# A change to a kernel

A Trainium2 kernel in raw Bass for eight cores. Each change is traced through the code before it is run; then its result is given, and at the end why.

## The inputs

From the reference program:

~~~python
kernel_name = 'mk_hybrid_d1_jaxref_r8_c9af60'
~~~

The reference program's inputs, by name, type and shape, before any split over the cores:

~~~text
L0_attn_a_hidden_states: float32 [8, 256, 128]
L0_attn_a_in_proj_w: float32 [512, 128]
L0_attn_a_conv_w: float32 [256, 1, 4]
L0_attn_a_conv_b: float32 [256]
L0_attn_a_A_log: float32 [4]
L0_attn_a_dt_w: float32 [4, 256]
L0_attn_a_dt_b: float32 [4]
L0_attn_a_B_w: float32 [256, 256]
L0_attn_a_C_w: float32 [256, 256]
L0_attn_a_D: float32 [4]
L0_attn_a_ln_w: float32 [256]
L0_attn_a_ln_b: float32 [256]
L0_attn_a_out_proj_w: float32 [128, 256]
L0_attn_b_W_DQ: float32 [64, 8]
L0_attn_b_W_UQ: float32 [8, 64]
L0_attn_b_W_DKV: float32 [128, 8]
L0_attn_b_W_UKV: float32 [16, 128]
L0_attn_b_W_QR: float32 [64, 8]
L0_attn_b_W_KR: float32 [64, 8]
L0_attn_b_W_O: float32 [8, 8]
L0_attn_b_q_norm_w: float32 [8]
L0_attn_b_k_norm_w: float32 [8]
L0_ffn_shared_w1: float32 [512, 128]
L0_ffn_shared_w2: float32 [128, 512]
L0_ffn_experts_w1: float32 [8, 512, 128]
L0_ffn_experts_w2: float32 [8, 128, 512]
L0_ffn_gate_w: float32 [8, 128]
~~~

## The kernel

This version passes the check below. Parts that the changes do not touch are left out, as marked.

~~~python
from contextlib import ExitStack
import numpy as np
import concourse.bass as bass
from concourse import mybir
F32 = mybir.dt.float32
F32R = mybir.dt.float32r
BF16 = mybir.dt.bfloat16
U32 = mybir.dt.uint32
I32 = mybir.dt.int32
ALU = mybir.AluOpType
ACT = mybir.ActivationFunctionType
AX = mybir.AxisListType
CORES = 8
P = 128
LN_EPS = 1e-5
RMS_EPS = 1.1920929e-07
MASKED = -1e30
def hybrid_kernel(nc, x, front_w, mamba_w, moe_w, latent_w, low_w, w_o_t, out):
    C, D = x.shape[1], x.shape[2]
    T = C * P
# ... lines 21 to 26 stand in the diff
    H = 16
    HD = D // H
    HG = 4
    NG = H // HG
    TILES = NG * C
    NSEC = 4
# ... lines 33 to 37 left out
    assert C == 2 and D == P and HALF == T and NE == 8
    with ExitStack() as ctx:
        def sb(name, shape, dt=F32, stack=ctx):
            return stack.enter_context(nc.sbuf_tensor(name, shape, dt))
        def sem(name):
            return ctx.enter_context(nc.semaphore(name))
        PS = ctx.enter_context(nc.psum_tensor("PS", [P, 8, 512], F32))
        X = sb("X", [P, C, D])
        ident = sb("ident", [P, 2 * P])
# ... lines 47 to 49 left out
        xn = sb("xn", [P, C, D])
# ... lines 51 to 62 left out
        latent_s = sb("latent_s", [P, 3 * HD])
        low_s = sb("low_s", [64, 4 * HD])
        w_o_s = sb("w_o_s", [HD, HD])
# ... lines 66 to 70 left out
        conv_w_s = field(front_s, KI * TAPS).rearrange("p (k t) -> p k t", k=KI)
        conv_b_s = field(front_s, KI)
        skip_s = field(front_s, KI)
        at[0] = 0
        dt_w_s = field(mamba_s, KI * NH).rearrange("p (k h) -> p k h", k=KI)
        bc_s = field(mamba_s, 2 * KI * DI)
        w_out_s = field(mamba_s, KI * D).rearrange("p (k n) -> p k n", k=KI)
        gate_w_s = field(mamba_s, NE)
        a_log_s, dt_b_s = (field(mamba_s, NH) for _ in range(2))
        ln_ws_s, ln_bs_s = (field(mamba_s, KI) for _ in range(2))
        qn_s, kn_s = (field(mamba_s, HD) for _ in range(2))
        small = sb("small", [HD, NSEC * HD])
        av = sb("av", [HD, HD])
        rep8 = sb("rep8", [HD, H, HD])
        wa_rep = sb("wa_rep", [P, NSEC * HD])
        w_all = sb("w_all", [P, NSEC, HG, HD])
# ... lines 87 to 105 left out
        mamba = ExitStack()
        raw = sb("raw", [P, 1 + NE, 2, HID], stack=mamba)
        xn_t = sb("xn_t", [P, TAPS - 1 + T], stack=mamba)
        w_tap = sb("w_tap", [P, TAPS, P], stack=mamba)
        conv_o = sb("conv_o", [P, T], stack=mamba)
        xs_t = sb("xs_t", [P, KI, T], stack=mamba)
# ... lines 112 to 122 stand in the diff
        dec = sb("dec", [P, NH, DEC], stack=mamba)
        mix = sb("mix", [P, NH, DEC], stack=mamba)
        yst = sb("yst", [P, C, 6], stack=mamba)
        ymv = sb("ymv", [P, C, 2], stack=mamba)
        ylg = sb("ylg", [P, C], stack=mamba)
        yrs = sb("yrs", [P, C], stack=mamba)
        gated = sb("gated", [P, C, DI], stack=mamba)
        g_t = sb("g_t", [P, C, DI], stack=mamba)
        mamba.close()
# ... lines 132 to 151 left out
        s_x = sem("s_x"); s_front = sem("s_front"); s_mw = sem("s_mw"); s_aw = sem("s_aw"); s_out = sem("s_out")
        s_raw = [sem(f"s_raw{k}") for k in range(1 + NE)]
        s_hi_a = sem("s_hi_a"); s_w_lo = sem("s_w_lo")
        s_const = sem("s_const"); s_ident = sem("s_ident"); s_rep = sem("s_rep"); s_head_in = sem("s_head_in")
        s_mv = sem("s_mv"); s_ln_lg = sem("s_ln_lg"); s_rs = sem("s_rs"); s_xn = sem("s_xn")
        s_stats = sem("s_stats"); s_x1 = sem("s_x1")
        s_zero = sem("s_zero"); s_xn_ps = sem("s_xn_ps"); s_xnt_a = sem("s_xnt_a"); s_xnt_d = sem("s_xnt_d")
        s_xc_ps = sem("s_xc_ps"); s_z_ps = sem("s_z_ps");
# ... lines 160 to 168 stand in the diff
        s_ob_ps = sem("s_ob_ps"); s_gated = sem("s_gated"); s_gt_ps = sem("s_gt_ps"); s_gt = sem("s_gt"); s_gt_d = sem("s_gt_d"); s_o_ps = sem("s_o_ps")
        s_ss = sem("s_ss"); s_sslg = sem("s_sslg"); s_rr = sem("s_rr")
        def pair(name):
            return [sem(f"{name}{m}") for m in range(2)]
        m_xt_ps = sem("m_xt_ps"); m_xh = pair("m_xh"); m_xl = sem("m_xl"); m_xt = pair("m_xt")
        m_lg_ps = sem("m_lg_ps"); m_lg = pair("m_lg"); m_gap = pair("m_gap"); m_th = pair("m_th")
        m_gates = pair("m_gates"); m_gates_ps = sem("m_gates_ps"); m_gates_t = pair("m_gates_t")
# ... lines 176 to 178 left out
        s_aw_ps = sem("s_aw_ps"); s_small = sem("s_small"); s_qrow = sem("s_qrow"); s_small2 = sem("s_small2")
        s_wrep = sem("s_wrep"); s_wall = sem("s_wall"); s_rowk = sem("s_rowk"); s_pads = sem("s_pads")
        s_xa_ps = sem("s_xa_ps"); s_xat = sem("s_xat"); s_qkvm_ps = sem("s_qkvm_ps"); s_sq = sem("s_sq"); s_kw = sem("s_kw")
        s_v = sem("s_v"); s_k2 = sem("s_k2"); s_q1 = sem("s_q1"); s_qhi = sem("s_qhi")
        s_qlo = sem("s_qlo"); s_khi = sem("s_khi"); s_klo = sem("s_klo"); s_kt_ps = sem("s_kt_ps"); s_qt_ps = sem("s_qt_ps")
        s_qt = sem("s_qt"); s_kz_a = sem("s_kz_a"); s_kz_d = sem("s_kz_d"); s_kt = sem("s_kt"); s_kz_p = sem("s_kz_p")
        s_seen = sem("s_seen"); s_m_ps = sem("s_m_ps"); s_max = sem("s_max")
        s_nm = sem("s_nm"); s_q2_ps = sem("s_q2_ps"); s_q2 = sem("s_q2"); s_e_ps = sem("s_e_ps"); s_exp = sem("s_exp")
        s_pv = sem("s_pv"); s_ot = sem("s_ot"); s_ot_d = sem("s_ot_d");
        s_ox = sem("s_ox"); s_or = sem("s_or"); s_div = sem("s_div")
        block = ctx.enter_context(nc.Block())
        EARLY = 4
        def rows(c):
            return slice(c * P, (c + 1) * P)
# ... lines 193 to 198 left out
        def chunks(n):
            return [slice(0, 2 * T)] if n < UNITS - 1 else [slice(0, T), slice(T, 2 * T)]
        def whole(n, cols):
            return PS[:, n % RING, cols] if n < UNITS - 1 else h_last[:, cols]
# ... lines 203 to 211 stand in the diff
        picked = picks[:, 32:32 + C * NE].rearrange("p (c e) -> p c e", c=C)
        ln_rs = [PS[:, 3 - c, 511:512] for c in range(C)]
        turned = PS[:, 6:6 + C, 0:P]
        def projected(bank, n):
            return PS[:, bank:bank + n, :].rearrange("p i (c n) -> p (i c) n", c=C)[:, :, 0:NSEC * HG * HD]
# ... lines 217 to 223 left out
        def wide(t, b, n):
            return part(t, b).rearrange("p t j e -> p (t j) e").unsqueeze(2).broadcast_to((P, TILES // 2 * HG, n, HD))
        @block.sync
        def _(sp):
            sp.dma_start(X[0:P // 2, :, :], x[0:P // 2]).then_inc(s_x, 16)
            sp.dma_start(front_s[0:P // 2, :], front_w[0:P // 2]).then_inc(s_front, 16)
            for dst, src in ((latent_s, latent_w), (low_s, low_w), (w_o_s, w_o_t)):
                sp.dma_start(dst[:, :], src).then_inc(s_aw, 16)
            sp.dma_start(mamba_s[:, :], mamba_w).then_inc(s_mw, 16)
            for k in range(1 + NE):
                sp.dma_start(raw[:, k, :, :], moe_w[k]).then_inc(s_raw[k], 16)
            for m in range(2):
# ... lines 236 to 238 left out
                for i, (e0, e1) in enumerate(((0, 2), (2, NE))):
                    sp.dma_start(gates_b[:, e0:e1, :].rearrange("p e t -> p (e t)"),
                                 gates_d[m][C * e0:C * e1, :].rearrange("(o j) p -> o (j p)", o=1)
                                 .broadcast_to((P, (e1 - e0) * T))).then_inc(m_gb[i][m], 16)
            sp.wait_ge(m_res[1], 1)
            sp.dma_start(out[:, 0, :], X[:, 0, :]).then_inc(s_out, 16)
            sp.wait_ge(s_out, 16 * C)
        @block.gpsimd
        def _(pool):
            def take_low(k, part):
                pool.wait_ge(s_hi_a, 2 * k + part + 1)
                pool.tensor_tensor(w_lo[:, k, part, :], raw[:, k, part, :], w_hi[:, k, part, :].bitcast(F32),
                                   ALU.subtract).then_inc(s_w_lo, 1)
            def constants():
                pool.memset(ident[:, :], 0.0).then_inc(s_const, 1)
                pool.wait_ge(s_const, 1)
                pool.affine_select(out=ident[:, 0:P], in_=ident[:, 0:P], compare_op=ALU.not_equal, fill=1.0,
# ... lines 256 to 258 left out
                pool.tensor_copy(rep8[:, :, :], ident[0:HD, 0:HD].unsqueeze(1).broadcast_to((HD, H, HD))).then_inc(s_rep, 1)
# ... lines 260 to 266 left out
                pool.tensor_tensor(head_in[:, :], head_of[:, 0:2 * HG], head_of[:, 2 * HG:H], ALU.add).then_inc(s_head_in, 1)
                pool.wait_ge(s_head_in, 1)
                pool.tensor_tensor(head_in[:, 0:HG], head_in[:, 0:HG], head_in[:, HG:2 * HG], ALU.add).then_inc(s_head_in, 1)
            def masks():
# ... lines 271 to 276 left out
                pool.affine_select(out=mask_st[:, :, :], in_=mask_st[:, :, :], compare_op=ALU.is_ge, fill=MASKED,
                                   base=0, pattern=[[0, 4], [1, P]], channel_multiplier=-1).then_inc(s_const, 1)
                pool.tensor_copy(ident_b[:, :], ident[:, 0:P]).then_inc(s_const, 1)
            def mamba_weights():
# ... lines 281 to 294 stand in the diff
                pool.tensor_tensor(w_all[:, :, :, :], wa_rep[:, :].rearrange("p (s e) -> p s e", s=NSEC).unsqueeze(2)
                                   .broadcast_to((P, NSEC, HG, HD)),
                                   head_in[:, 0:HG].unsqueeze(1).unsqueeze(3).broadcast_to((P, NSEC, HG, HD)),
                                   ALU.mult).then_inc(s_wall, 1)
# ... lines 299 to 313 left out
            def hide_future(g):
                pairs = [[0, HG], [1, P]]
                for c, at_ in enumerate((0, T)):
                    pool.wait_ge(s_exp, 2 * g + c + 1)
                    pool.affine_select(out=probs[:, g % 3, :, at_:at_ + P], in_=probs[:, g % 3, :, at_:at_ + P],
# ... lines 319 to 332 stand in the diff
            late_keys()
            pool.wait_ge(s_kz_p, HG)
            for g in range(NG - 1):
                hide_future(g)
        @block.scalar
        def _(act):
# ... lines 339 to 346 left out
            def round_high(k, part):
                act.wait_ge(s_raw[k], 16)
                act.copy(w_hi[:, k, part, :], raw[:, k, part, :]).then_inc(s_hi_a, 1)
            def mamba_act():
                act.dma_start(X[P // 2:P, :, :], x[P // 2:P]).then_inc(s_x, 16)
# ... lines 352 to 355 left out
                act.copy(xn_t[:, TAPS - 1:TAPS - 1 + P], PS[:, 0, 0:P]).then_inc(s_xnt_a, 1)
# ... lines 357 to 359 left out
                act.activation(xs_t[:, 0, :], PS[:, 2, 0:T], ACT.Silu, bias=conv_b_s[:, 0:1]).then_inc(s_xs, 1)
                act.wait_ge(s_tap, TAPS)
                act.activation(xs_t[:, 1, :], conv_o[:, :], ACT.Silu).then_inc(s_xs, 1)
# ... lines 363 to 365 left out
                act.wait_ge(s_nabs, 1)
                act.activation(u[:, :, :], nabs[:, :, :], ACT.Exp).then_inc(s_u, 1)
                act.wait_ge(s_u, 1)
                act.activation(lg[:, :, :], u[:, :, :], ACT.Ln, bias=1.0).then_inc(s_lg, 1)
                act.wait_ge(s_mw, 16)
                act.activation(ea[:, :], a_log_s, ACT.Exp).then_inc(s_ea, 1)
                act.wait_ge(s_la, 1)
# ... lines 373 to 382 stand in the diff
                    act.copy(c_t[:, k, :], PS[:, (1, 7)[k], 0:T]).then_inc(s_ct, 1)
                for k in range(1, EARLY):
                    for part in range(2):
                        round_high(k, part)
                def turned_gate(c):
                    act.wait_ge(s_zt_ps, c + 1)
                    act.copy(z_t[:, c, :], PS[:, 5 + c, 0:DI]).then_inc(s_zt, 1)
                turned_gate(0)
                act.wait_ge(s_gt_ps, 1)
                act.copy(g_t[:, 0, :], PS[:, 2, 0:DI]).then_inc(s_gt, 1)
                turned_gate(1)
                act.wait_ge(s_ymv, C)
# ... lines 395 to 407 stand in the diff
                    ln_root(3)
                    act.preload_act_table(ACT.Silu)
                def hidden(n):
                    act.wait_ge(m_up[m], n + 1)
                    if n >= RING:
                        act.wait_ge(m_lo[m], n - RING + 1)
                        act.wait_ge(m_down[m], n - RING + 1)
# ... lines 415 to 420 stand in the diff
                hidden(1)
                act.wait_ge(m_gap[m], 1)
                act.activation(th[:, :], gap[:, :], ACT.Tanh, scale=0.5).then_inc(m_th[m], 1)
# ... lines 424 to 427 left out
            def attn_act():
                both_logs()
                ln_root(2)
                for c in range(C):
                    act.wait_ge(s_xa_ps, c + 1)
                    act.copy(xa_t[:, rows(c)], turned[:, c, :]).then_inc(s_xat, 1)
# ... lines 434 to 443 left out
                def key_high(b):
                    act.wait_ge(s_k2, b + 1)
                    act.copy(slots(k_pad, b, 0, 2).bitcast(F32R), wide(k2, b, 2)).then_inc(s_khi, 1)
                def query_high(b):
                    act.wait_ge(s_q1, b + 1)
                    act.copy(slots(q_pad, b, 0, 3)[:, :, 0:3:2, :].bitcast(F32R), wide(q1, b, 2)).then_inc(s_qhi, 1)
                def value_columns(b):
                    act.wait_ge(s_k2, b + 1)
                    act.copy(part(v_pad, b)[:, :, :, 0:HD], section(b, 2)).then_inc(s_v, 1)
                def turned_keys(g):
                    act.wait_ge(s_kt_ps, 1)
                    for j in range(HG // 2):
                        lanes = slice(SLOT * j, SLOT * (j + 1))
                        act.copy(k_z[lanes, g, j, :], PS[lanes, 4, g * T:(g + 1) * T]).then_inc(s_kz_a, 1)
                def turned_queries(g):
                    act.wait_ge(s_qt_ps, 1)
                    act.copy(q_t[:, 0, g, :], PS[:, 7, g * T:(g + 1) * T]).then_inc(s_qt, 1)
                def queries_out(g):
                    act.wait_ge(s_q2_ps, g + 1)
                    act.copy(q_t[:, 1, g, :], PS[:, 3, 0:T]).then_inc(s_q2, 1)
                def values_out(g):
                    act.wait_ge(s_pv, g + 1)
                    act.copy(o_t[:, g, :], PS[:, o_bank(g), 0:T]).then_inc(s_ot, 1)
# ... lines 467 to 484 left out
                act.copy(k_t[:, :, :], PS[:, 5, :].rearrange("p (g t) -> p g t", g=2)).then_inc(s_kt, 1)
                act.wait_ge(s_qt_ps, 2)
                act.copy(q_t[:, 0, 2:NG, :], PS[:, 3, :].rearrange("p (g t) -> p g t", g=2)).then_inc(s_qt, 1)
                act.wait_ge(s_kt, 1)
                for j in range(HG):
                    lanes = slice(SLOT * j, SLOT * (j + 1))
                    act.copy(k_z[lanes, 2, j, :], k_t[lanes, 0, :]).then_inc(s_kz_a, 1)
# ... lines 492 to 511 left out
            act.dma_start(out[:, 1, :], X[:, 1, :]).then_inc(s_out, 16)
        @block.tensor
        def _(pe):
            eye = ident[:, 0:P]
            def keep_clock(n, bank):
                for _ in range(n):
                    pe.matmul(PS[:, bank, :], still[:, 0:P], still[:, :], start=True, stop=True)
            def mamba_pe():
                pe.wait_ge(s_ident, 1)
                for c in range(C):
                    pe.wait_ge(s_xn, c + 1)
                    pe.transpose(PS[:, c, 0:P], xn[:, c, :], eye).then_inc(s_xn_ps, 1)
                pe.wait_ge(s_front, 2 * 16)
                for t in range(TAPS):
                    mm = pe.transpose(tap_rows[:, t, :], conv_w_s[:, 0, t:t + 1].broadcast_to((P, P)), eye)
# ... lines 527 to 533 left out
                    mm = pe.matmul(PS[:, 2, 0:T], w_tap[:, t, :], xn_t[:, t:t + T], start=t == 0, stop=t == TAPS - 1)
                mm.then_inc(s_xc_ps, 1)
                for c in range(C):
                    first = TAPS - 1 + c * P
# ... lines 538 to 564 stand in the diff
                                     start=k == 0 and place == 0, stop=k == KI - 1 and (place == 1 or bank > 0))
                def turned_decays(half):
                    for h in (2 * half, 2 * half + 1):
                        for c in range(C):
                            at_ = (h % 2) * T + c * P
                            mm = pe.transpose(PS[:, 2 + half, at_:at_ + P], AB[:, c, h:h + 1].broadcast_to((P, P)), eye)
                    mm.then_inc(s_ab_ps, 1)
                project(0, 0, 0, 0, 0)
# ... lines 573 to 585 stand in the diff
                pe.wait_ge(s_bt, 1)
                lanes = [slice(HP * i, HP * (i + 1)) for i in range(2)]
                for k in range(KI):
                    pe.wait_ge(s_ct, k + 1)
# ... lines 590 to 594 left out
                pe.wait_ge(s_skip, KI)
                for c in range(C):
                    for k in range(KI):
                        pe.matmul(PS[:, c, k * P:(k + 1) * P], xs_t[:, k, rows(c)], skip_d[:, k, :], start=k == 0, stop=False)
                def y_first(h):
                    pe.wait_ge(s_mix, h + 1)
                    own = slice(h * HP, (h + 1) * HP)
                    return pe.matmul(PS[:, 0, own], mix[:, h, 0:P], xdt[:, 0, own], start=False, stop=h == NH - 1)
                def y_second(h):
                    own = slice(h * HP, (h + 1) * HP)
                    pe.matmul(PS[:, 1, own], mix[:, h, P:T], xdt[:, 0, own], start=False, stop=False)
                    return pe.matmul(PS[:, 1, own], mix[:, h, T:DEC], xdt[:, 1, own], start=False, stop=h == NH - 1)
# ... lines 607 to 614 left out
                def turned_gate(c):
                    for k in range(KI):
                        mm = pe.transpose(PS[:, 5 + c, k * P:(k + 1) * P], z_act[:, c, k * P:(k + 1) * P], eye)
                    mm.then_inc(s_zt_ps, 1)
# ... lines 619 to 625 stand in the diff
                    pe.wait_ge(s_gated, c + 1)
# ... lines 627 to 657 stand in the diff
                def up_weights(n, i):
                    e, h = n // 2, n % 2
                    return (w[:, e, 0, (2 * h + i) * P:(2 * h + i + 1) * P] for w in (w_hi, w_lo))
                def up_from_high(n, i):
# ... lines 662 to 694 left out
                    mm.then_inc(m_down[m], 1)
                def logits_of_rows():
                    pe.wait_ge(m_xt[m], 1)
                    for c in range(C):
# ... lines 699 to 704 stand in the diff
                up_from_high(1, 0)
                pe.wait_ge(m_xl, m + 1)
                up_from_low(0, 0)
                up_from_high(0, 1)
                up_from_low(0, 1).then_inc(m_up[m], 1)
                logits_of_rows()
# ... lines 711 to 716 stand in the diff
                        pe.wait_ge(m_lg[m], 1)
                        pe.wait_ge(m_gates[m], 1)
                        pe.transpose(PS[0:C * NE, 7, 0:P], gates[:, :, :].rearrange("p e c -> p (e c)"),
                                     eye).then_inc(m_gates_ps, 1)
# ... lines 721 to 724 left out
                for c in range(C):
                    pe.matmul(PS[:, 6 + c, 0:P], acc[:, rows(c)], eye, start=True, stop=False)
                for c in range(C):
                    pe.wait_ge(m_gated[m], NE + c + 1)
                    pe.matmul(PS[:, 6 + c, 0:P], gy[:, NE % 2, rows(c)], eye, start=False, stop=True).then_inc(m_acc_ps[m], 1)
            def attn_pe():
                keep_clock(9, 0)
                for c in range(C):
                    pe.wait_ge(s_xn, C * 2 + c + 1)
                    pe.transpose(turned[:, c, :], xn[:, c, :], eye).then_inc(s_xa_ps, 1)
                pe.wait_ge(s_wall, 1)
                for half in range(2):
                    for c in range(C):
                        pe.wait_ge(s_xat, c + 1)
                        for i in (2 * half, 2 * half + 1):
                            strip = slice(i * SLOT, (i + 1) * SLOT)
                            mm = pe.matmul(PS[:, i, c * 2 * P:c * 2 * P + NSEC * HG * HD], xa_t[strip, rows(c)],
                                           w_all[strip, :, :, :].rearrange("p s j e -> p (s j e)"), start=True, stop=True)
                    mm.then_inc(s_qkvm_ps, 1)
                keep_clock(11, 5)
                def turn_pad(pad, bank, at_, g):
                    for c in range(C):
                        mm = pe.transpose(PS[:, bank, at_ + c * P:at_ + (c + 1) * P],
                                          pad[:, C * g + c, :, :].rearrange("p j s -> p (j s)"), eye)
# ... lines 749 to 776 left out
                def second_maxima(g):
                    wide = m_banks(g)[0]
                    for b in range(2):
                        both = PS[:, wide + b, :].rearrange("p (j t) -> p j t", j=2)
                        for c in range(C):
                            mm = pe.matmul(both[:, :, rows(c)], q_t[:, 0, g, P:T], k_z[:, g, 2 * b:2 * b + 2, rows(c)],
# ... lines 783 to 831 left out
                def turn_keys(half):
                    pe.wait_ge(s_klo, half + 1)
                    turn_pad(k_pad, 4 + half, 0, 2 * half)
                    turn_pad(k_pad, 4 + half, T, 2 * half + 1).then_inc(s_kt_ps, 1)
                def turn_queries(half):
                    pe.wait_ge(s_qlo, half + 1)
                    turn_pad(q_pad, (7, 3)[half], 0, 2 * half)
                    turn_pad(q_pad, (7, 3)[half], T, 2 * half + 1).then_inc(s_qt_ps, 1)
# ... lines 840 to 844 left out
                keep_clock(3, 5)
# ... lines 846 to 874 left out
                for half in range(2):
                    for i in range(2):
                        g = 2 * half + i
# ... lines 878 to 881 left out
                        for c in range(C):
                            mm = pe.transpose(PS[:, 4 * half + c, i * P:(i + 1) * P], o_t[:, g, rows(c)], eye)
                    mm.then_inc(s_or, 1)
                keep_clock(12, 6)
# ... lines 886 to 890 left out
        def _(dve):
            def tile_stats(n, c):
                dve.bn_stats(ln_st[:, c, :], X[:, c, :]).then_inc(s_stats, 1)
                dve.wait_ge(s_stats, C * n + c + 1)
                dve.bn_aggr(ln_mv[:, c, :], ln_st[:, c, :]).then_inc(s_mv, 1)
            def normalise(n):
                for c in range(C):
                    dve.wait_ge(s_rs, C * n + c + 1)
                    dve.scalar_tensor_tensor(xn[:, c, :], X[:, c, :], ln_mv[:, c, 0:1], ln_rs[c].broadcast_to((P, D)),
                                             ALU.subtract, ALU.mult).then_inc(s_xn, 1)
            def convolution():
                dve.wait_ge(s_xc_ps, 1)
                dve.tensor_scalar(conv_o[:, :], PS[:, 3, 0:T], conv_w_s[:, 1, TAPS - 1:TAPS], conv_b_s[:, 1:2],
                                  ALU.mult, ALU.add).then_inc(s_tap, 1)
                for delay in range(1, TAPS):
                    dve.wait_ge(s_tap, delay)
                    dve.scalar_tensor_tensor(conv_o[:, delay:T], PS[:, 3, 0:T - delay],
                                             conv_w_s[:, 1, TAPS - 1 - delay:TAPS - delay], conv_o[:, delay:T],
# ... lines 909 to 935 stand in the diff
            def decays():
                def decay(h):
                    dve.wait_ge(s_ab_ps, h // 2 + 1)
                    a = PS[:, 2 + h // 2, (h % 2) * T:(h % 2 + 1) * T]
                    dve.tensor_tensor_scan(dec[:, h, 0:T], a, ident[:, :], 0.0, ALU.mult, ALU.add)
                    dve.tensor_tensor_scan(dec[:, h, T:DEC], a[:, P:T], ident[:, 0:P], 0.0, ALU.mult, ALU.add).then_inc(s_dec, 1)
                def weigh(h):
                    dve.wait_ge(s_dec, h + 1)
                    dve.wait_ge(s_g_ps, h + 1)
                    dve.tensor_tensor(mix[:, h, :], dec[:, h, :], PS[:, 4 + h, 0:DEC], ALU.mult).then_inc(s_mix, 1)
                for h in range(NH - 1):
                    decay(h)
                weigh(0)
                decay(NH - 1)
                for h in range(1, NH):
                    weigh(h)
            def gate_rows():
                for c in range(C):
# ... lines 954 to 958 left out
                    dve.scalar_tensor_tensor(gated[:, c, :], PS[:, c, 0:DI], ymv[:, c, 0:1], z_act[:, c, :],
                                             ALU.subtract, ALU.mult).then_inc(s_gated, 1)
                dve.wait_ge(s_gt_ps, C)
                dve.tensor_copy(g_t[:, 1, :], PS[:, 3, 0:DI]).then_inc(s_gt_d, 1)
            def mamba_dve():
# ... lines 964 to 971 left out
                def tap_weights(first):
                    own = slice(first, first + TAPS // 2)
                    dve.tensor_tensor(w_tap[:, own, :], w_in_s[:, 0:P].unsqueeze(1).broadcast_to((P, TAPS // 2, P)),
                                      tap_rows[:, own, :], ALU.mult).then_inc(s_w_tap, 1)
# ... lines 976 to 982 left out
                dve.wait_ge(s_mw, 16)
                dve.scalar_tensor_tensor(row_k[:, :, :], qn_s.unsqueeze(1).broadcast_to((P, HG, HD)), HD ** -0.5,
                                         kn_s.unsqueeze(1).broadcast_to((P, HG, HD)), ALU.mult, ALU.mult).then_inc(s_rowk, 1)
# ... lines 986 to 1002 stand in the diff
                    dve.wait_ge(m_xt_ps, C * m + c + 1)
                    dve.tensor_copy(XH[:, rows(c)], turned[:, c, :]).then_inc(m_xh[m], 1)
                dve.wait_ge(m_xh[m], C)
                dve.tensor_tensor(XL[:, :].rearrange("p (c t) -> p c t", c=C), turned,
                                  XH[:, :].rearrange("p (c t) -> p c t", c=C).bitcast(F32), ALU.subtract).then_inc(m_xl, 1)
                def low(n):
                    for i, cols in enumerate(chunks(n)):
                        dve.wait_ge(m_hi[m], n + 1 + i)
                        dve.tensor_tensor(h_lo[:, n % RING, cols], whole(n, cols), h_hi[:, n % RING, cols].bitcast(F32),
                                          ALU.subtract).then_inc(m_lo[m], 1)
                def best():
# ... lines 1014 to 1018 left out
                    dve.drain()
                    dve.tensor_copy(top_s, top[:, :, 0:2])
                    dve.drain()
                    dve.tensor_tensor(gap[:, :], top[:, :, 0], top_s[:, :, 1], ALU.subtract).then_inc(m_gap[m], 1)
                    for c in range(C):
                        dve.max_index(top_i[:, c, :], top[:, c, :], logits[:, c, :])
                def pick_experts():
                    dve.drain()
                    dve.tensor_copy(top_if, top_i[:, :, 0:2])
                    dve.wait_ge(s_const, 9)
                    dve.drain()
                    for i in range(2):
                        dve.tensor_tensor(pick[:, i, :, :], iota[:, :].unsqueeze(1).broadcast_to((P, C, NE)),
                                          top_if[:, :, i:i + 1].broadcast_to((P, C, NE)), ALU.is_equal)
                def gate_rows():
                    dve.wait_ge(m_th[m], 1)
                    for i in range(2):
                        dve.tensor_scalar(top_p[:, i, :], th[:, :], 0.5 - i, 0.5, ALU.mult, ALU.add)
                    dve.drain()
                    for i in range(2):
                        dve.tensor_tensor((pick[:, 0, :, :], picked)[i], pick[:, i, :, :],
                                          top_p[:, i, :].unsqueeze(2).broadcast_to((P, C, NE)), ALU.mult)
                    dve.drain()
                    dve.tensor_tensor(gates[:, :, :].rearrange("p e c -> p c e"), pick[:, 0, :, :], picked,
                                      ALU.add).then_inc(m_gates[m], 1)
                def gate(e):
                    dve.wait_ge(m_down[m], 2 * (e + 1))
                    o = PS[:, down_bank(e), 0:T]
                    if e == 0:
                        dve.tensor_copy(acc[:, :], o).then_inc(m_acc[m], 1)
                        dve.drain().then_inc(m_gated[m], 1)
# ... lines 1050 to 1054 left out
                    dve.tensor_tensor(gy[:, e % 2, :], gates_b[:, e - 1, :], o, ALU.mult).then_inc(m_gated[m], 1)
                def add(e):
                    dve.wait_ge(m_gated[m], e + 1)
                    dve.wait_ge(m_acc[m], e)
                    dve.tensor_tensor(acc[:, :], acc[:, :], gy[:, e % 2, :], ALU.add).then_inc(m_acc[m], 1)
                low(0)
                best()
                low(1)
                pick_experts()
                low(2)
                gate_rows()
                low(3)
# ... lines 1067 to 1069 left out
                for n in range(4, UNITS):
# ... lines 1071 to 1074 left out
                    low(n)
                    if n in expert_at:
                        add(expert_at[n])
                gate(NE - 1)
                add(NE - 1)
                dve.wait_ge(m_down[m], UNITS)
                for c in range(C):
                    dve.tensor_tensor(gy[:, NE % 2, rows(c)], gates_b[:, NE - 1, rows(c)], PS[:, down_bank(NE), rows(c)],
                                      ALU.mult).then_inc(m_gated[m], 1)
                for c in range(C):
                    dve.wait_ge(m_acc_ps[m], c + 1)
                    dve.tensor_tensor(X[:, c, :], X[:, c, :], PS[:, 6 + c, 0:P], ALU.add).then_inc(m_res[m], 1)
# ... lines 1087 to 1090 left out
            def attn_dve():
                normalise(2)
                dve.wait_ge(s_rowk, 1)
                def weigh_keys(b):
                    dve.wait_ge(s_sq, b + 1)
                    dve.tensor_tensor(part(kw, b), section(b, 1), row_k[:, :, :].unsqueeze(1).broadcast_to((P, 4, HG, HD)),
                                      ALU.mult).then_inc(s_kw, 1)
                def mean_squares(b):
                    dve.wait_ge(s_sq, b + 1)
                    dve.tensor_reduce(part(ss, b).rearrange("p t s j -> p (t s j)"),
                                      sq[:, 4 * b:4 * b + 4, :].rearrange("p t (n e) -> p (t n) e", e=HD),
                                      AX.X, ALU.add).then_inc(s_ss, 1)
                def roots(b, s):
                    return part(ss, b)[:, :, s, :].unsqueeze(3).broadcast_to((P, TILES // 2, HG, HD))
                def keys(b):
                    dve.wait_ge(s_kw, b + 1)
                    dve.wait_ge(s_rr, b + 1)
                    dve.tensor_tensor(part(k1, b), part(kw, b), roots(b, 1), ALU.mult)
                    dve.tensor_tensor(part(q1, b), section(b, 0), roots(b, 0), ALU.mult).then_inc(s_q1, 1)
                def rotated(b):
                    dve.drain()
                    dve.tensor_tensor(part(k2, b), part(k1, b), section(b, 3), ALU.add).then_inc(s_k2, 1)
                def key_low(b):
                    dve.wait_ge(s_khi, b + 1)
                    dve.tensor_tensor(slots(k_pad, b, 2, 1).bitcast(F32R), wide(k2, b, 1), slots(k_pad, b, 0, 1),
                                      ALU.subtract).then_inc(s_klo, 1)
                def query_low(b):
                    dve.wait_ge(s_qhi, b + 1)
                    dve.tensor_tensor(slots(q_pad, b, 1, 1).bitcast(F32R), wide(q1, b, 1), slots(q_pad, b, 0, 1),
                                      ALU.subtract).then_inc(s_qlo, 1)
# ... lines 1121 to 1140 left out
                for g in range(NG):
                    wide_, narrow = m_banks(g)
                    dve.wait_ge(s_m_ps, 2 * g + 1)
                    dve.tensor_reduce(neg_max[:, g, 0, :], PS[:, narrow, :].rearrange("p (j t) -> p j t", j=HG), AX.X, ALU.max,
                                      negate=True).then_inc(s_max, 1)
                    dve.wait_ge(s_m_ps, 2 * g + 2)
                    dve.tensor_reduce(neg_max[:, g, 1, :], PS[:, wide_:wide_ + 2, :].rearrange("p k (j t) -> p (k j) t", j=2),
                                      AX.X, ALU.max, negate=True).then_inc(s_max, 1)
# ... lines 1149 to 1152 left out
                    dve.tensor_tensor(nm_lo.bitcast(F32R), neg_max[:, g, :, :], nm_hi, ALU.subtract).then_inc(s_nm, 1)
# ... lines 1154 to 1157 left out
                def row_values(half):
                    return PS[:, 4 * half:4 * half + C, 0:2 * P].rearrange("p c (h e) -> p c h e", e=SLOT)
                def sums(half):
                    dve.wait_ge(s_or, half + 1)
                    dve.reciprocal(den[:, half], row_values(half)[:, :, :, HD]).then_inc(s_div, 1)
                def divided(half):
                    dve.wait_ge(s_div, 2 * half + 1)
                    dve.tensor_tensor(o_r[:, half], row_values(half)[:, :, :, 0:HD],
                                      den[:, half].unsqueeze(3).broadcast_to((P, C, H // 2, HD)), ALU.mult).then_inc(s_div, 1)
                def added(half):
                    dve.wait_ge(s_div, 2 * half + 2)
                    own = X[:, :, half * H // 2 * HD:(half + 1) * H // 2 * HD]
                    dve.tensor_tensor(own, own, o_r[:, half].rearrange("p c h e -> p c (h e)"), ALU.add).then_inc(s_ox, 1)
# ... lines 1171 to 1183 left out
def kernel(**inputs):
# ... lines 1185 to 1196 left out
    shared = dict(
        front_w=np.concatenate([a["in_proj_w"].T, on_partitions(a["conv_w"].reshape(-1, a["conv_w"].shape[-1])),
                                on_partitions(a["conv_b"].reshape(-1, 1)),
                                on_partitions(np.repeat(a["D"], a["in_proj_w"].shape[0] // 2 // len(a["D"])).reshape(-1, 1))], axis=1),
# ... lines 1201 to 1219 left out
~~~

## The check

Each version is built for the chip and then run in the instruction-level simulator with its race detector on. The run must end, and the outputs must be finite and agree with the reference within bounds. A version can fail by a data race, a semaphore race, a deadlock, NaN or inf, wrong values, a read of memory that it has not written, or a refusal by the build. The simulator fills memory that was never written with NaN and refuses most reads of bytes that still belong to an earlier tile.

## Change 1, to the kernel above

~~~diff
--- before.py
+++ after.py
@@ -21,6 +21,7 @@
     KI, NH, TAPS = 2, 4, 4
     DI = KI * P
     HP = DI // NH
+    HEAD = HP + NH
     NE = moe_w.shape[0] - 1
     HID = moe_w.shape[3]
     HALF = HID // 2
@@ -112,11 +113,12 @@
         z_act = sb("z_act", [P, C, DI], stack=mamba)
         xdt = sb("xdt", [P, C, DI], stack=mamba)
         ea = sb("ea", [P, NH], stack=mamba)
-        nabs, vp, u, lg, DT_s, la, AB = (sb(f"dt_{n}", [P, C, NH], stack=mamba)
-                                         for n in ("nabs", "vp", "u", "lg", "DT", "la", "AB"))
+        v_half, v, nabs, vp, q, u, lg, DT_s, la, AB = (sb(f"dt_{n}", [P, C, NH], stack=mamba)
+                                                       for n in ("half", "v", "nabs", "vp", "q", "u", "lg", "DT", "la", "AB"))
         b_t = sb("b_t", [P, KI, T], stack=mamba)
         c_t = sb("c_t", [P, KI, T], stack=mamba)
         skip_d = sb("skip_d", [P, KI, P], stack=mamba)
+        turn_w = sb("turn_w", [P, KI, 2 * HEAD], stack=mamba)
         wo_w = sb("wo_w", [P, KI, D], stack=mamba)
         wo_b = sb("wo_b", [P, KI, D], stack=mamba)
         z_t = sb("z_t", [P, C, DI], stack=mamba)
@@ -160,9 +162,9 @@
         s_tap_row = sem("s_tap_row"); s_w_tap = sem("s_w_tap"); s_tap = sem("s_tap")
         s_z = sem("s_z"); s_zt_ps = sem("s_zt_ps"); s_zt = sem("s_zt"); s_wo = sem("s_wo");
         s_skip = sem("s_skip"); s_v_ps = sem("s_v_ps")
-        s_xs = sem("s_xs"); s_ea = sem("s_ea")
+        s_turn_w = sem("s_turn_w"); s_xs = sem("s_xs"); s_ea = sem("s_ea")
         s_nabs = sem("s_nabs"); s_u = sem("s_u"); s_lg = sem("s_lg")
-        s_la = sem("s_la"); s_ab = sem("s_ab"); s_b_ps = sem("s_b_ps"); s_c_ps = sem("s_c_ps"); s_xr_ps = sem("s_xr_ps")
+        s_la = sem("s_la"); s_ab = sem("s_ab"); s_b_ps = sem("s_b_ps"); s_c_ps = sem("s_c_ps")
         s_bt = sem("s_bt"); s_ct = sem("s_ct"); s_xdt = sem("s_xdt")
         s_ab_ps = sem("s_ab_ps"); s_dec = sem("s_dec"); s_g_ps = sem("s_g_ps"); s_mix = sem("s_mix")
         s_y_ps = sem("s_y_ps"); s_yst = sem("s_yst"); s_ymv = sem("s_ymv"); s_ylg = sem("s_ylg"); s_yrs = sem("s_yrs")
@@ -203,9 +205,10 @@
         DOWN_BANKS = (4, 6, 7, 5)
         def down_bank(e):
             return DOWN_BANKS[e % len(DOWN_BANKS)]
-        x_rows = PS[:, 5:5 + C, 0:KI * P]
-        v, w, e_w, r_w, DT, v_raw = (PS[:, 3, T + C * NH * i:T + C * NH * (i + 1)].rearrange("p (c h) -> p c h", c=C)
-                                     for i in range(6))
+        x_and_steps = PS[:, 5:5 + C, 0:NH * HEAD]
+        x_rows = x_and_steps.rearrange("p c (h e) -> p c h e", h=NH)[:, :, :, 0:HP]
+        v_parts = [x_and_steps[:, :, 2 * HEAD * (k + 1) - NH:2 * HEAD * (k + 1)] for k in range(KI)]
+        w, n_r, DT = (PS[:, 3, T + C * NH * i:T + C * NH * (i + 1)].rearrange("p (c h) -> p c h", c=C) for i in range(3))
         tap_rows = PS[:, 4, :].rearrange("p (t n) -> p t n", t=TAPS)
         picks = PS[:, 5, 384:512]
         top_s, top_if, top_p = (picks[:, 4 * i:4 * (i + 1)].rearrange("p (a b) -> p a b", a=2) for i in range(3))
@@ -281,14 +284,18 @@
                 pool.wait_ge(s_front, 2 * 16)
                 for k in range(KI):
                     pool.tensor_scalar(skip_d[:, k, :], ident[:, 0:P], skip_s[:, k:k + 1], None, ALU.mult).then_inc(s_skip, 1)
+            def turning_weights():
+                pool.memset(turn_w[:, :, :], 0.0).then_inc(s_turn_w, 1)
+                pool.wait_ge(s_turn_w, 1)
+                for k in range(KI):
+                    pool.tensor_copy(turn_w[:, k, :].rearrange("p (h e) -> p h e", h=2)[:, :, 0:HP],
+                                     ident[:, 0:P].rearrange("p (h e) -> p h e", h=2)).then_inc(s_turn_w, 1)
             def output_weights():
                 pool.wait_ge(s_mw, 16)
+                pool.tensor_copy(turn_w[:, :, 2 * HEAD - NH:2 * HEAD], dt_w_s).then_inc(s_turn_w, 1)
                 for t, by in ((wo_b, ln_bs_s), (wo_w, ln_ws_s)):
                     for k in range(KI):
                         pool.tensor_scalar(t[:, k, :], w_out_s[:, k, :], by[:, k:k + 1], None, ALU.mult).then_inc(s_wo, 1)
-            def query_row():
-                pool.wait_ge(s_small, 3)
-                pool.tensor_tensor(small[:, 3 * HD:4 * HD], small[:, 3 * HD:4 * HD], qn_s[0:HD, :], ALU.mult).then_inc(s_qrow, 1)
             def attention_weights():
                 pool.wait_ge(s_wrep, 1)
                 pool.wait_ge(s_head_in, 2)
@@ -319,14 +326,13 @@
                                        compare_op=ALU.is_ge, fill=0.0, base=0, pattern=pairs,
                                        channel_multiplier=-1).then_inc(s_seen, 1)
             constants()
+            turning_weights()
             mamba_weights()
             masks()
             output_weights()
             for k in range(1 + NE):
                 for part in range(2):
                     take_low(k, part)
-                if k == 1:
-                    query_row()
                 if k == NE - 1:
                     attention_weights()
             attention_pads()
@@ -373,10 +379,6 @@
                 act.activation(AB[:, :, :], la[:, :, :], ACT.Exp, scale=-1.0).then_inc(s_ab, 1)
                 act.wait_ge(s_b_ps, 1)
                 act.copy(b_t[:, :, :], PS[:, 0, :].rearrange("p (q t) -> p q t", q=KI)).then_inc(s_bt, 1)
-                act.wait_ge(s_aw_ps, 1)
-                act.copy(av[:, :], PS[0:HD, 7, 4 * HD:5 * HD]).then_inc(s_small, 1)
-                act.mul(small[:, 3 * HD:4 * HD], PS[0:HD, 7, 3 * HD:4 * HD], HD ** -0.5).then_inc(s_small, 1)
-                act.copy(small[:, 0:2 * HD], PS[0:HD, 7, 0:2 * HD]).then_inc(s_small, 1)
                 for k in range(KI):
                     round_high(0, k)
                     act.wait_ge(s_c_ps, k + 1)
@@ -395,13 +397,14 @@
                 act.activation(ylg[:, :], ymv[:, :, 1], ACT.Ln, bias=LN_EPS).then_inc(s_ylg, 1)
                 act.wait_ge(s_ylg, 1)
                 act.activation(yrs[:, :], ylg[:, :], ACT.Exp, scale=-0.5).then_inc(s_yrs, 1)
-                act.wait_ge(s_aw_ps, 2)
-                act.copy(small[:, 2 * HD:3 * HD], PS[0:HD, 7, 5 * HD:6 * HD]).then_inc(s_small2, 1)
                 for part in range(2):
                     round_high(EARLY, part)
-                act.wait_ge(s_aw_ps, 3)
-                act.copy(wa_rep[:, :], PS[:, 7, 0:NSEC * HD]).then_inc(s_wrep, 1)
+                act.wait_ge(s_aw_ps, 1)
+                act.copy(av[:, :], PS[0:HD, 3, 4 * HD:5 * HD]).then_inc(s_small, 1)
+                act.copy(small[:, 0:2 * HD], PS[0:HD, 3, 0:2 * HD]).then_inc(s_small, 1)
                 ln_root(1)
+                act.wait_ge(s_aw_ps, 2)
+                act.copy(small[:, 2 * HD:3 * HD], PS[0:HD, 2, 0:HD]).then_inc(s_small2, 1)
                 act.preload_act_table(ACT.Silu)
             def moe_act(m):
                 if m == 1:
@@ -415,6 +418,9 @@
                     for cols in chunks(n):
                         act.activation(h_hi[:, n % RING, cols], PS[:, n % RING, cols], ACT.Silu)
                         act.activation(whole(n, cols), PS[:, n % RING, cols], ACT.Silu).then_inc(m_hi[m], 1)
+                if m == 0:
+                    act.wait_ge(s_aw_ps, 3)
+                    act.copy(wa_rep[:, :], PS[:, 2, 0:NSEC * HD]).then_inc(s_wrep, 1)
                 act.wait_ge(m_xl, m + 1)
                 act.copy(xt[:, :].rearrange("p (c t) -> p c t", c=C), turned).then_inc(m_xt[m], 1)
                 hidden(0)
@@ -538,27 +544,14 @@
                     mm = pe.matmul(PS[:, 4, c * DI:(c + 1) * DI], xn_t[:, first:first + P], w_in_s[:, DI:2 * DI],
                                    start=True, stop=True)
                 mm.then_inc(s_z_ps, 1)
-                def rows_of_x(k):
+                pe.wait_ge(s_mw, 16)
+                pe.wait_ge(s_turn_w, 2 + KI)
+                for k in range(KI):
+                    pe.wait_ge(s_xs, k + 1)
                     for c in range(C):
-                        mm = pe.transpose(x_rows[:, c, k * P:(k + 1) * P], xs_t[:, k, rows(c)], eye)
-                    return mm
-                def attention_products():
-                    pe.wait_ge(s_aw, 16 * 3)
-                    low = [low_s[:, i * HD:(i + 1) * HD] for i in range(4)]
-                    dkv, uk, uv = (latent_s[:, i * HD:(i + 1) * HD] for i in range(3))
-                    for i, a, b in ((0, low[0], low[1]), (1, dkv, uk), (3, low[3], low[2]), (4, uv, dkv)):
-                        mm = pe.matmul(PS[0:HD, 7, i * HD:(i + 1) * HD], a, b, start=True, stop=True)
-                    mm.then_inc(s_aw_ps, 1)
-                attention_products()
-                pe.wait_ge(s_mw, 16)
-                pe.wait_ge(s_xs, 2)
-                for c in range(C):
-                    for k in range(KI):
-                        mm = pe.matmul(v_raw[:, c, :], xs_t[:, k, rows(c)], dt_w_s[:, k, :], start=c == 0 and k == 0,
-                                       stop=c == C - 1 and k == KI - 1)
+                        mm = pe.matmul(x_and_steps[:, c, 2 * HEAD * k:2 * HEAD * (k + 1)], xs_t[:, k, rows(c)], turn_w[:, k, :],
+                                       start=True, stop=True)
                 mm.then_inc(s_v_ps, 1)
-                rows_of_x(0)
-                rows_of_x(1).then_inc(s_xr_ps, 1)
                 def project(bank, weights, n, place, k):
                     first = (weights * KI + k) * DI + n * P
                     return pe.matmul(PS[:, bank, place * T:(place + 1) * T], bc_s[:, first:first + P], xs_t[:, k, :],
@@ -573,13 +566,12 @@
                 project(0, 0, 0, 0, 1)
                 project(0, 0, 1, 1, 0)
                 project(0, 0, 1, 1, 1).then_inc(s_b_ps, 1)
+                project(1, 1, 0, 0, 0)
                 pe.wait_ge(s_ab, 1)
                 turned_decays(0)
-                project(1, 1, 0, 0, 0)
                 project(1, 1, 0, 0, 1).then_inc(s_c_ps, 1)
                 pe.wait_ge(s_xdt, 1)
                 turned_decays(1)
-                pe.wait_ge(s_small, 3)
                 project(7, 1, 1, 0, 0)
                 project(7, 1, 1, 0, 1).then_inc(s_c_ps, 1)
                 pe.wait_ge(s_z, 1)
@@ -619,7 +611,7 @@
                 def norm_biases(c):
                     pe.wait_ge(s_zt, c + 1)
                     for k in range(KI):
-                        mm = pe.matmul(PS[:, 4, c * D:(c + 1) * D], z_t[:, c, k * P:(k + 1) * P], wo_b[:, k, :],
+                        mm = pe.matmul(PS[:, (4, 7)[c], c * D:(c + 1) * D], z_t[:, c, k * P:(k + 1) * P], wo_b[:, k, :],
                                        start=k == 0, stop=k == KI - 1)
                     mm.then_inc(s_ob_ps, 1)
                 def turned_rows(c):
@@ -627,31 +619,41 @@
                     for k in range(KI):
                         mm = pe.transpose(PS[:, 2 + c, k * P:(k + 1) * P], gated[:, c, k * P:(k + 1) * P], eye)
                     mm.then_inc(s_gt_ps, 1)
+                def output(c):
+                    pe.wait_ge((s_gt, s_gt_d)[c], 1)
+                    for k in range(KI):
+                        mm = pe.matmul(PS[:, 5 + c, 0:D], g_t[:, c, k * P:(k + 1) * P], wo_w[:, k, :],
+                                       start=k == 0, stop=k == KI - 1)
+                    mm.then_inc(s_o_ps, 1)
+                def attention_products():
+                    pe.wait_ge(s_aw, 16 * 3)
+                    low = [low_s[:, i * HD:(i + 1) * HD] for i in range(4)]
+                    dkv, uk, uv = (latent_s[:, i * HD:(i + 1) * HD] for i in range(3))
+                    for i, a, b in ((0, low[0], low[1]), (1, dkv, uk), (3, low[3], low[2]), (4, uv, dkv)):
+                        mm = pe.matmul(PS[0:HD, 3, i * HD:(i + 1) * HD], a, b, start=True, stop=True)
+                    mm.then_inc(s_aw_ps, 1)
                 turned_gate(0)
                 turned_rows(0)
                 turned_gate(1)
                 pe.wait_ge(s_wo, KI)
                 norm_biases(0)
-                pe.matmul(PS[0:HD, 7, 5 * HD:6 * HD], av[:, :], w_o_s[:, :], start=True, stop=True).then_inc(s_aw_ps, 1)
+                pe.wait_ge(s_wo, 2 * KI)
                 turned_rows(1)
+                output(0)
                 norm_biases(1)
-                pe.wait_ge(s_wo, 2 * KI)
-                for c in range(C):
-                    pe.wait_ge((s_gt, s_gt_d)[c], 1)
-                    for k in range(KI):
-                        mm = pe.matmul(PS[:, 5 + c, 0:D], g_t[:, c, k * P:(k + 1) * P], wo_w[:, k, :],
-                                       start=k == 0, stop=k == KI - 1)
-                    mm.then_inc(s_o_ps, 1)
+                output(1)
+                attention_products()
+                pe.wait_ge(s_small, 1)
+                pe.matmul(PS[0:HD, 2, 0:HD], av[:, :], w_o_s[:, :], start=True, stop=True).then_inc(s_aw_ps, 1)
+                keep_clock(2, 1)
+            def repeated_weights():
                 pe.wait_ge(s_small2, 1)
                 pe.wait_ge(s_qrow, 1)
                 pe.wait_ge(s_rep, 1)
-                pe.matmul(PS[:, 7, 0:NSEC * HD], rep8[:, :, :].rearrange("e h f -> e (h f)"), small[:, :],
+                pe.matmul(PS[:, 2, 0:NSEC * HD], rep8[:, :, :].rearrange("e h f -> e (h f)"), small[:, :],
                           start=True, stop=True).then_inc(s_aw_ps, 1)
-                keep_clock(6, 1)
             def moe_pe(m):
                 def turn_rows():
-                    if m == 0:
-                        pe.wait_ge(s_wrep, 1)
                     for c in range(C):
                         pe.wait_ge(s_xn, C * (1 + 2 * m) + c + 1)
                         pe.transpose(turned[:, c, :], xn[:, c, :], eye).then_inc(m_xt_ps, 1)
@@ -699,6 +701,8 @@
                         mm = pe.matmul(PS[:, 7, c * NE:(c + 1) * NE], xt[:, rows(c)], gate_w_s, start=True, stop=True)
                     mm.then_inc(m_lg_ps, 1)
                 turn_rows()
+                if m == 0:
+                    repeated_weights()
                 pe.wait_ge(m_xh[m], C)
                 pe.wait_ge(s_w_lo, 1)
                 up_from_high(0, 0)
@@ -711,6 +715,8 @@
                 up_from_low(1, 0)
                 up_from_high(1, 1)
                 up_from_low(1, 1).then_inc(m_up[m], 1)
+                if m == 0:
+                    pe.wait_ge(s_wrep, 1)
                 up(2)
                 for n in range(UNITS):
                     if n == 3:
@@ -909,27 +915,26 @@
                                              ALU.mult, ALU.add).then_inc(s_tap, 1)
             def step_sizes():
                 dve.wait_ge(s_v_ps, 1)
-                dve.tensor_tensor(v, v_raw, dt_b_s.unsqueeze(1).broadcast_to((P, C, NH)), ALU.add)
+                dve.tensor_tensor(v_half[:, :, :], v_parts[0], dt_b_s.unsqueeze(1).broadcast_to((P, C, NH)), ALU.add)
                 dve.drain()
-                dve.tensor_scalar(vp[:, :, :], v, 0.0, None, ALU.max)
+                dve.tensor_tensor(v[:, :, :], v_half[:, :, :], v_parts[1], ALU.add)
                 dve.drain()
-                dve.scalar_tensor_tensor(nabs[:, :, :], vp[:, :, :], -2.0, v, ALU.mult, ALU.add).then_inc(s_nabs, 1)
+                dve.scalar_tensor_tensor(nabs[:, :, :], v[:, :, :], -1.0, v[:, :, :], ALU.mult, ALU.min).then_inc(s_nabs, 1)
+                dve.tensor_scalar(vp[:, :, :], v[:, :, :], 0.0, None, ALU.max)
                 dve.wait_ge(s_u, 1)
                 dve.tensor_scalar(w, u[:, :, :], 1.0, None, ALU.add)
+                dve.tensor_tensor(q[:, :, :], vp[:, :, :], u[:, :, :], ALU.add)
                 dve.drain()
-                dve.scalar_tensor_tensor(e_w, w, -1.0, u[:, :, :], ALU.add, ALU.subtract)
-                dve.drain()
-                dve.tensor_tensor(r_w, vp[:, :, :], e_w, ALU.subtract)
+                dve.scalar_tensor_tensor(n_r, w, -1.0, q[:, :, :], ALU.add, ALU.subtract)
                 dve.wait_ge(s_lg, 1)
                 dve.drain()
-                dve.tensor_tensor(DT, lg[:, :, :], r_w, ALU.add)
+                dve.tensor_tensor(DT, lg[:, :, :], n_r, ALU.subtract)
                 dve.wait_ge(s_ea, 1)
                 dve.drain()
                 dve.tensor_tensor(la[:, :, :], DT, ea[:, :].unsqueeze(1).broadcast_to((P, C, NH)), ALU.mult).then_inc(s_la, 1)
                 dve.tensor_copy(DT_s[:, :, :], DT)
                 dve.drain()
-                dve.wait_ge(s_xr_ps, 1)
-                dve.tensor_tensor(heads(xdt[:, :, :]), heads(x_rows),
+                dve.tensor_tensor(heads(xdt[:, :, :]), x_rows,
                                   DT_s[:, :, :].unsqueeze(3).broadcast_to((P, C, NH, HP)), ALU.mult).then_inc(s_xdt, 1)
             def heads(t):
                 return t.rearrange("p c (h e) -> p c h e", h=NH)
@@ -986,17 +991,19 @@
                 step_sizes()
                 decays()
                 gate_rows()
-                dve.wait_ge(s_ob_ps, C)
-                dve.tensor_tensor(X[:, :, :], X[:, :, :], PS[:, 4, 0:C * D].rearrange("p (c n) -> p c n", c=C),
-                                  ALU.add).then_inc(s_x1, 1)
                 dve.wait_ge(s_yrs, 1)
-                dve.wait_ge(s_x1, 1)
-                for c in range(C):
+                for c in range(C):
+                    dve.wait_ge(s_ob_ps, c + 1)
+                    dve.tensor_tensor(X[:, c, :], X[:, c, :], PS[:, (4, 7)[c], c * D:(c + 1) * D], ALU.add).then_inc(s_x1, 1)
                     dve.wait_ge(s_o_ps, c + 1)
+                    dve.wait_ge(s_x1, 2 * c + 1)
                     dve.scalar_tensor_tensor(X[:, c, :], PS[:, 5 + c, 0:D], yrs[:, c:c + 1], X[:, c, :],
                                              ALU.mult, ALU.add).then_inc(s_x1, 1)
-                    dve.wait_ge(s_x1, c + 2)
+                    dve.wait_ge(s_x1, 2 * c + 2)
                     tile_stats(1, c)
+                dve.wait_ge(s_small, 2)
+                dve.scalar_tensor_tensor(small[:, 3 * HD:4 * HD], PS[0:HD, 3, 3 * HD:4 * HD], HD ** -0.5, qn_s[0:HD, :],
+                                         ALU.mult, ALU.mult).then_inc(s_qrow, 1)
             def moe_dve(m):
                 normalise(1 + 2 * m)
                 for c in range(C):
~~~

### Trace

1. Hunks in order.
 - HEAD = 64+4 = 68.
 - New SBUF tiles: v_half, v, q ([P,2,4]) and turn_w [P,2,136].
 - Semaphores: s_turn_w added, s_xr_ps removed.
 - PSUM views: x_and_steps is banks 5 and 6, columns 0:272. x_rows is its heads and v_parts its tails. w, n_r, DT lie in bank 3 from column 256.
 - Pool: turning_weights and a dt_w copy added; query_row removed.
 - ACT: the early bank-7 copies removed. av and small[0:2HD] now come from bank 3, small[2HD:3HD] from bank 2, and wa_rep from bank 2 inside moe_act(0).
 - PE: x and step sizes come from one matmul. project(1,…) is moved, norm_biases uses banks 4 and 7, output(0) moves before norm_biases(1), attention_products (bank 3) moves late, and repeated_weights goes into moe_pe(0).
 - DVE: step_sizes rewritten, the X update is per tile, and s_qrow is now incremented by DVE.

2. Shapes of the new projection. Matmul k writes columns 136k to 136k+136 of bank 5+c. turn_w has 64 identity columns, 4 zeros, 64 identity columns, then dt_w at 132:136. Head h thus starts at 68h, which matches `"p c (h e) -> p c h e"` with e=68 and `[0:HP]`. v_parts are 132:136 and 268:272, also a match. Both k use `start=True, stop=True`; clearing bits leaves k=0's data in place, as the Trainium skill's PSUM page says, and nothing accumulates afterwards.

3. Is turn_w written before PE reads it? memset takes s_turn_w to 1, Pool waits for 1, two copies take it to 3, and the dt_w copy (after s_mw 16) to 4. PE does `pe.wait_ge(s_turn_w, 2 + KI)`, which is 4. All the increments are Pool's, and the full total is awaited. Closed.

4. Arithmetic of step_sizes. nabs = min(-v, v) = -|v|; vp = max(v,0); w = 1+u; q = vp+u; n_r = (w-1)-q; DT = lg-n_r = lg+vp+u-(w-1). The old DT was lg+vp-((w-1)-u), the same quantity. Each instruction has at most one PSUM tensor input (v_parts[0] with dt_b, v_half with v_parts[1], w with q, n_r with lg). Operands are legal and the values agree.

5. Ordering in step_sizes. v_half, drain, v, drain, then:
 `dve.scalar_tensor_tensor(nabs…).then_inc(s_nabs, 1)`
 `dve.tensor_scalar(vp…, ALU.max)`
 `dve.wait_ge(s_u, 1)`
 `dve.tensor_scalar(w, u…)`
 `dve.tensor_tensor(q[:, :, :], vp[:, :, :], u[:, :, :], ALU.add)`
 `dve.drain()`.
 What orders the write of vp before q reads it? vp carries no increment. s_u is incremented by ACT's Exp, which waits on s_nabs, and s_nabs is incremented by nabs, an instruction in front of vp. So s_u=1 shows only that nabs finished. No drain stands between vp and q; the next drain follows q. The old text drained straight after vp.
 The Vector page of the Trainium skill says the pipeline flush does not make a same-engine read-after-write safe. It also reports that one intervening operation removed the stale read when measured; here w intervenes, so silicon would probably give the right values. That is a measurement and not an edge: no wait or drain covers vp. Elsewhere this kernel drains even with an operation between: k1, then q1, then `dve.drain()` in rotated. With the race detector on, the vp to q pair is an unordered write and read on every schedule.

6. Bank 2 at the end of mamba. PE: attention_products (s_aw_ps 1), `pe.wait_ge(s_small, 1)`, then the matmul into `PS[0:HD, 2, 0:HD]`. ACT: copy av (s_small 1), copy small from bank 3 (s_small 2), `ln_root(1)`, and only then `act.wait_ge(s_aw_ps, 2)`. `ln_rs = [PS[:, 3 - c, 511:512]…]` puts tile 1's root in bank 2 and tile 0's in bank 3. DVE's normalise reads ln_rs; the body of ln_root is left out, but its place and name indicate that ACT writes there. The statistics it needs come after s_o_ps 2, which PE signals before attention_products. Nothing printed then orders PE's bank-2 matmul against ACT's write to bank 2, quadrant 0. The columns differ, but the PSUM page counts the same bank and quadrant as a collision. Possible, resting partly on an unseen body.

7. Bank 3 likewise. DVE waits s_small 2 and reads `PS[0:HD, 3, 3 * HD:4 * HD]`, while ACT, past that increment, goes on to ln_root(1), whose tile 0 lies in bank 3. No printed wait separates them. A second possible bank conflict.

8. Banks 4 to 7 otherwise. norm_biases(0) in bank 4 and (1) in bank 7 follow s_gated, so DVE's weigh reads of those banks are over. ACT's copy of bank 7 into c_t is covered by PE's `s_ct` waits. output(0) in bank 5 follows the s_zt 1 wait of norm_biases(0). output(1) in bank 6 follows norm_biases(1), with s_zt 2. attention_products in bank 3 follows output(1)'s s_gt_d wait, so g_t[1] has been read. These close.

9. X update: s_x1 runs 1, 2, 3, 4 and the waits are 2c+1 and 2c+2, so 1, 2, 3, 4. All are DVE's own increments in order. Correct.

10. Deadlock. turn_rows needs s_xn 4, then ln_root(1), then the statistics: none waits on later PE work. repeated_weights needs s_small2 (ACT, after s_aw_ps 2, already issued), s_qrow (DVE, before normalise) and s_rep. ACT in moe_act waits s_aw_ps 3, which PE reaches after turn_rows. PE then waits s_wrep before up(2), and ACT gives it before hidden. s_xr_ps disappears together with its wait, and Pool's wait for s_small 3 leaves with query_row. No cycle.

11. Bank 2 in moe: repeated_weights comes after s_xn 4, so normalise(1) has read ln_rs. `pe.wait_ge(s_wrep, 1)` holds up(2) until ACT has read bank 2. Ordered.

12. Weighing. The values agree, operands are legal and no cycle appears. The first fault met is vp read by q with nothing between that completes the write, certain in program order. The two bank conflicts around ln_root are possible later ones and belong to the same class. The forecast is a report of a data race, most likely on dt_vp; the residual chance of a pass lies in a detector that accepts the intervening operation.

Verdict before the run: it fails with a data race (chance of passing: 22 in 100).

### Result

The version failed with a data race.

~~~text
RaceCondition: Single-core race (core 0)
READ(dt_vp) without proper synchronization with prior op WRITE(dt_vp) which is DVE instruction #22, but this READ is only synchronized with DVE instructions through #21.
Prior Instruction I-1560 : DVE TensorScalarPtr out=[dt.float32@dt_vp_set:[[8, 128], [1, 8]]] in=[dt.float32@dt_v_set:[[8, 128], [1, 8]], 0] op0=AluOpType.max reverse0=False op1=AluOpType.bypass reverse1=False apply_transpose=False is_tensor_scalar_addr=False is_scalar_tensor_tensor=False is_tensor_tensor_scan=False negate_second_output=False 
Current Instruction I-1563 : DVE TensorTensor out=[dt.float32@dt_q_set:[[8, 128], [1, 8]]] in=[dt.float32@dt_vp_set:[[8, 128], [1, 8]], dt.float32@dt_u_set:[[8, 128], [1, 8]]] op=AluOpType.add 
~~~

## Trying a fix

Step 5 of the trace found this. I-1560, DVE #22, writes `dt_vp`; I-1563, the add into `q`, reads it, synchronized only through #21, the `nabs` instruction that increments `s_nabs`. A `dve.drain()` straight after `vp` completes #22 without delaying `nabs`.

~~~diff
--- before.py
+++ after.py
@@ -922,4 +922,5 @@
                 dve.scalar_tensor_tensor(nabs[:, :, :], v[:, :, :], -1.0, v[:, :, :], ALU.mult, ALU.min).then_inc(s_nabs, 1)
                 dve.tensor_scalar(vp[:, :, :], v[:, :, :], 0.0, None, ALU.max)
+                dve.drain()
                 dve.wait_ge(s_u, 1)
                 dve.tensor_scalar(w, u[:, :, :], 1.0, None, ALU.add)
~~~

The drain completes the write of `vp` before `q` reads it, and the existing drain after `q` covers `w` and `q` for `n_r`. No count, wait or space total changes, and a drain awaits no other engine, so no deadlock is added. The remaining risk is a fault the first one hid, above all the bank 2 and bank 3 accesses around `ln_root(1)` in steps 6 and 7, which rest on a left-out body. A pass is the likelier outcome. Chance of passing: 82 in 100.

The patched version failed with a data race.

~~~text
PsumBankConflict: PSUM bank conflict (core 0): DVE READ(PS) and the earlier Activation WRITE(PS) both use PSUM bank 3, partitions 0-31, and nothing orders them: the earlier instruction is Activation instruction #36 and engine DVE is only synchronized with Activation instructions through #34. Two engines may not access one 2048-byte PSUM bank within the same 32-partition quadrant at the same time, reads included and whether or not their bytes overlap (here partitions 0-127 on Activation and 0-7 on DVE): the bank is one single-ported RAM per partition and the hardware does not arbitrate. On trn2 the NEFF runs to completion and NRT reports TRAINIUM_NC_ERROR_TYPE_PSUM_COLLISION (NRT_EXEC_COMPLETED_WITH_ERR, code 1004), a colliding read can return corrupted data and a colliding Activation or DVE write is mostly dropped; measured for every pairing of a PE write, an Activation read or write and a DVE read or write in one block, clean across quadrants and across banks. Order the two with a semaphore wait, or put them on different banks. (neuron-cc's scheduler fences such pairs, in a pass con
~~~

### A second try, on top of the first

The first cause was right and its fault is gone; a hidden one shows, the one step 7 suspected. The DVE read of bank 3, partitions 0-7, is the `s_qrow` product from `PS[0:HD, 3, 3 * HD:4 * HD]`. The Activation write on partitions 0-127, #36, is likely tile 0's root in `ln_rs[0]`, inside the left-out `ln_root`. DVE's `s_small` wait covers only through #34, likely the copy into `small[:, 0:2 * HD]`. The message is cut near its end. `ln_root(1)` must wait for `s_qrow`, after DVE's read. Step 6 names the same slip in bank 2: tile 1's root against PE's product of `av` and `w_o_s`. Taking the `s_aw_ps` wait for 2 and its copy before `ln_root(1)` mends that pair.

~~~diff
--- before.py
+++ after.py
@@ -403,7 +403,8 @@
                 act.copy(av[:, :], PS[0:HD, 3, 4 * HD:5 * HD]).then_inc(s_small, 1)
                 act.copy(small[:, 0:2 * HD], PS[0:HD, 3, 0:2 * HD]).then_inc(s_small, 1)
-                ln_root(1)
                 act.wait_ge(s_aw_ps, 2)
                 act.copy(small[:, 2 * HD:3 * HD], PS[0:HD, 2, 0:HD]).then_inc(s_small2, 1)
+                act.wait_ge(s_qrow, 1)
+                ln_root(1)
                 act.preload_act_table(ACT.Silu)
             def moe_act(m):
~~~

Both roots now follow DVE's read of bank 3 and PE's write of bank 2. No cycle arises: PE's second product needs only `s_small` 1, and DVE's `s_qrow` needs `s_small` 2, both given before the new waits, and neither follows `ln_root(1)`. All totals stay. A further bank conflict, or a conflict with a left-out line, could still show, but steps 8 and 11 order the other printed accesses, so a pass is likely. Chance of passing: 85 in 100.

The patched version passed the check.

The run passed. It confirms that both edits together clear the check, though the patched version was not run on a chip. The patch cures the faults. The bank 2 half was not run alone, and the reading of `ln_root` rests on its left-out body. Given up is any overlap of `ln_root(1)` with the attention products. Bank 0, read for the last time before `turned_rows(1)`, would likely have served for the first products.

## Why change 1 failed

The rule, from the VectorE page of the Trainium skill: a same-engine read-after-write needs completion, not issue order. Before the change `vp` came first, then a drain, then `nabs` with the increment, so `vp` was covered. On a chip the same page measured that one intervening DVE op removed the stale read, and `w` intervenes. Probably only the checker objects to this pair, which was not run on a chip.

The second fault has its own rule, from the PSUM page: two engines may not use one bank within one 32-partition quadrant at the same time, whatever the columns. Before the change the attention products stood in bank 7. The first of them were copied out before PE's `project(7, 1, 1, 0, 0)`, which waited for `s_small` 3, and `query_row` worked in SBUF on Pool, so none of them met the roots in banks 2 and 3. The change brought them there around `ln_root(1)`. Unlike the first pair, this kind of conflict has been measured on trn2 to raise an error and to corrupt reads.

The trace in hindsight. The forecast was right. Step 5 decided the first result: `s_u` vouches for `nabs`, not for the later `vp`, and no drain precedes `q`.

Step 7 was borne out by the second run: once the first fault was mended, the check reported bank 3, read by DVE and written by ACT. Step 6 is the same hazard in bank 2. No message named it, and the patched version orders both banks at once, so it was not confirmed by itself.

One slip, in step 8: "so g_t[1] has been read". The `s_gt_d` wait shows that DVE has read bank 3 and written `g_t[1]`; the bank conclusion stands.

Recounts hold: HEAD 68, 272 columns, `s_turn_w` 4, `s_x1` 1 to 4. Step 5's `rotated` example rests on left-out calls.

To carry over. When a rewrite moves a Vector instruction behind the one that carries the increment, check that each later same-engine read of its output is covered by a drain, or by a wait on an increment carried by that write or by a later compute instruction of the engine. A wait returning through another engine covers only instructions up to the one that signalled. When it moves work to another PSUM bank, order it against every other engine's use of that bank and quadrant, not only against the same columns.
